# A change to a kernel

A Trainium2 kernel in raw Bass. Each change is traced through the code before it is run; then its result is given, and at the end why.

## The inputs

From the reference program:

~~~python
kernel_name = 'mk_seq_preln_d2_jaxref_r8_2b5cf1'
~~~

The reference program's inputs, by name, type and shape:

~~~text
L0_attn_x: float32 [1, 2048, 128]
L0_attn_wq: float32 [128, 1024]
L0_attn_wk: float32 [128, 1024]
L0_attn_wv: float32 [128, 1024]
L0_attn_wo: float32 [1024, 128]
L0_attn_ws1: float32 [128, 32]
L0_attn_bs1: float32 [32]
L0_attn_ws2: float32 [32, 1]
L0_attn_bs2: float32 [1]
L0_ffn_q_proj_w: float32 [128, 128]
L0_ffn_router_w: float32 [48, 128]
L0_ffn_aux_keys: float32 [512, 128]
L0_ffn_aux_values: float32 [512, 128]
L0_ffn_reliability_mask: float32 [512]
L0_ffn_unc_w1: float32 [32, 128]
L0_ffn_unc_b1: float32 [32]
L0_ffn_unc_w2: float32 [1, 32]
L0_ffn_unc_b2: float32 [1]
L0_ffn_gate_w1: float32 []
L0_ffn_gate_bias: float32 []
L1_attn_Wq: float32 [128, 128]
L1_attn_bq: float32 [128]
L1_attn_Wk: float32 [128, 128]
L1_attn_bk: float32 [128]
L1_attn_Wv: float32 [128, 128]
L1_attn_bv: float32 [128]
L1_attn_Wo: float32 [128, 128]
L1_attn_bo: float32 [128]
L1_ffn_alpha: float32 []
L1_ffn_w_gate: float32 [128, 8]
L1_ffn_b_gate: float32 [8]
L1_ffn_W1m: float32 [128, 512]
L1_ffn_b1m: float32 [512]
L1_ffn_W2m: float32 [512, 128]
L1_ffn_b2m: float32 [128]
L1_ffn_W1e: float32 [8, 128, 512]
L1_ffn_b1e: float32 [8, 512]
L1_ffn_W2e: float32 [8, 512, 128]
L1_ffn_b2e: float32 [8, 128]
~~~

## The kernel

This version passes the check below. Parts that the changes do not touch are left out, as marked.

~~~python
from contextlib import ExitStack
import numpy as np
import concourse.bass as bass
from concourse import mybir
F32 = mybir.dt.float32
BF16 = mybir.dt.bfloat16
U32 = mybir.dt.uint32
ACT = mybir.ActivationFunctionType
ALU = mybir.AluOpType
AX_X = mybir.AxisListType.X
P = 128
N = 2048
D = 128
NT = N // P
BANK = 512
NC = N // BANK
TPB = BANK // P
EPS = 1e-5
H0, HD0, G0 = 16, 64, 32
PAIRS = H0 // 2
WL = P + G0
F32_LOW = -3.4028234663852886e38
MASKED = -1e30
RD, NKEY, UH = 48, 512, 32
H1, HD1 = 16, 8
PARTS = 3
QROWS = PARTS * PARTS * HD1
MROW = QROWS
KROWS = QROWS + PARTS
VCOLS = 32
# ... lines 31 to 35 left out
def ln_block(nc, m, tag, loads=()):
    with ExitStack() as ctx:
# ... lines 38 to 45 left out
        POOL_TILE = TPB - 1
        mv = m.moments[:, :].rearrange("p (t c) -> p t c", c=2)
        @block.sync
        def _(sp):
            for dst, src in loads:
                sp.dma_start(dst, src, allow_slow_non_contiguous=True).then_inc(loaded, 16)
# ... lines 52 to 54 left out
        def _(dve):
# ... lines 56 to 61 left out
            nc.vector.tensor_scalar(m.rstd[:, :], mv[:, :, 1], EPS, None, ALU.add).then_inc(variance_steps, 1)
# ... lines 63 to 65 left out
            for t in range(NT):
                if t % TPB != POOL_TILE:
# ... lines 68 to 70 left out
        def _(pool):
            pool.wait_ge(rstd_ready, 1)
            for t in range(POOL_TILE, NT, TPB):
# ... lines 74 to 76 left out
        def _(act):
            act.wait_ge(variance_steps, 2 * NT + 1)
            nc.scalar.activation(m.std[:, :], m.rstd[:, :], ACT.Sqrt).then_inc(std_ready, 1)
            for c in range(NC):
                act.wait_ge(turned, c + 1)
                nc.scalar.activation(m.xnT[:, c * BANK:(c + 1) * BANK], m.psum[:, c, :], ACT.Copy)
        @block.tensor
        def _(pe):
            for c in range(NC):
                pe.wait_ge(xn_ready, (TPB - 1) * (c + 1))
                pe.wait_ge(xn_pool_ready, c + 1)
                for i in range(TPB):
                    t = TPB * c + i
                    mm = nc.tensor.transpose(m.psum[:, c, i * P:(i + 1) * P], m.xn[:, t * D:(t + 1) * D], m.ident[:, :])
                mm.then_inc(turned, 1)
def setup_block(nc, m, a):
    with ExitStack() as ctx:
        zeroed = ctx.enter_context(nc.semaphore("zeroed"))
        patterned = ctx.enter_context(nc.semaphore("patterned"))
        loaded = ctx.enter_context(nc.semaphore("loaded"))
        block = ctx.enter_context(nc.Block())
        @block.sync
        def _(sp):
            sp.dma_start(m.x[:, :].rearrange("p (t d) -> p t d", d=D),
                         a["L0_attn_x"][0].rearrange("(t p) d -> p t d", p=P)).then_inc(loaded, 16)
            sp.dma_start(m.ws1[:, :], a["L0_attn_ws1"]).then_inc(loaded, 16)
            sp.dma_start(m.bs1[:, :], a["L0_attn_bs1"].rearrange("(p o) -> p o", o=1)).then_inc(loaded, 16)
            sp.dma_start(m.ws2[:, :], a["L0_attn_ws2"]).then_inc(loaded, 16)
            sp.dma_start(m.bs2[:, :], a["L0_attn_bs2"].rearrange("(o c) -> o c", o=1).broadcast_to([P, 1])).then_inc(loaded, 16)
            sp.wait_ge(loaded, 5 * 16)
        @block.gpsimd
# ... lines 108 to 126 stand in the diff
        def sem(name):
# ... lines 128 to 144 stand in the diff
        gate_s = sb("gate_s", [P, 1])
        gate_m = sb("gate_m", [P, 1], U32)
        w_loaded = (sem("w_even_loaded"), sem("w_odd_loaded"))
        wo_loaded = (sem("wo_even_loaded"), sem("wo_odd_loaded"))
        zeroed = sem("zeroed0")
        ws2_spread = sem("ws2_spread")
        token_copied = sem("token_copied")
        score_hidden = sem("score_hidden")
        score_gelu = sem("score_gelu")
        score_ready = sem("score_ready")
        score_saved = sem("score_saved")
        low_ready = sem("low_ready")
        gtok_ready = sem("gtok_ready")
        q_ready, q_saved = sem("q_ready"), sem("q_saved")
# ... lines 159 to 165 stand in the diff
        o_ready, o_saved = sem("o_ready"), sem("o_saved")
        wo_done, y_added = sem("wo_done"), sem("y_added")
        later_loaded = sem("later_loaded")
        block = ctx.enter_context(nc.Block())
# ... lines 170 to 176 stand in the diff
            k = i % NT - LAG
            if i < 0 or k < 0 or i >= ROUND or (i >= NT and not more):
                return None
            return i // NT + 1, k // 3, "qkv"[k % 3]
        @block.sync
        def _(sp):
            def load_w(pair, b):
                for i, w in enumerate((a["L0_attn_wq"], a["L0_attn_wk"], a["L0_attn_wv"])):
                    sp.dma_start(w_cur[:, b, i, :], w[:, bass.ds(pair * P, P)]).then_inc(w_loaded[b], 16)
            def load_wo(pair, b):
# ... lines 187 to 190 left out
            for dst, src in loads:
                sp.dma_start(dst, src, allow_slow_non_contiguous=True).then_inc(later_loaded, 16)
            with sp.Fori(0, LAST) as r:
# ... lines 194 to 196 left out
                for b in range(2):
                    sp.wait_ge(wo_done, r * ROUND + (b + 1) * NT)
# ... lines 199 to 201 left out
        def _(pe):
            nc.tensor.matmul(m.psum[0:UH, J_B, 0:1], m.ws1[:, :], m.xnT[:, 0:1], start=True, stop=True).then_inc(score_hidden, 1)
            pe.wait_ge(score_gelu, 1)
            pe.wait_ge(ws2_spread, 1)
            nc.tensor.matmul(m.psum[:, Y_B, 0:1], ws2r[:, :], gate_h[:, :], start=True, stop=True).then_inc(score_ready, 1)
            pe.wait_ge(gtok_ready, 1)
            def project_globals(b):
                nc.tensor.matmul(gk_ps, w_cur[:, b, 1, :], gtok[:, 0:G0], start=True, stop=True)
                nc.tensor.matmul(gv_ps, gtok[:, :], w_cur[:, b, 2, :], start=True, stop=True).then_inc(g_ready, 1)
            def project(b, c, what, bank):
                if what == "v":
                    for i in range(TPB):
                        t = TPB * c + i
                        mm = nc.tensor.matmul(m.psum[:, bank, i * P:(i + 1) * P], m.xnT[:, t * P:(t + 1) * P],
                                              w_cur[:, b, 2, :], start=True, stop=True)
                    mm.then_inc(v_ready, 1)
                elif what == "q":
                    nc.tensor.matmul(m.psum[:, bank, :], w_cur[:, b, 0, :], m.xnT[:, c * BANK:(c + 1) * BANK],
                                     start=True, stop=True).then_inc(q_ready, 1)
                else:
                    nc.tensor.matmul(m.psum[:, bank, :], w_cur[:, b, 1, :], m.xnT[:, c * BANK:(c + 1) * BANK],
                                     start=True, stop=True).then_inc(k_ready, 1)
            def step(r, i, more=True):
                if i < ROUND or more:
                    b, s = i // NT % 2, i % NT
                    if s == 0:
                        pe.wait_ge(q_saved, r * 2 * NC + (i // NT + 1) * NC)
# ... lines 229 to 238 stand in the diff
                    pe.wait_ge(w_loaded[q % 2], (r + q // 2) * 48 + 48)
                    pe.wait_ge(v_saved, r * 2 * NC + q * NC)
                    project_globals(q % 2)
# ... lines 242 to 267 stand in the diff
                    b = w // NT
                    if w % NT == 0:
                        pe.wait_ge(wo_loaded[b], r * 16 + 16)
                    pe.wait_ge(o_saved, r * ROUND + w + 1)
                    if w % TPB == 0:
                        pe.wait_ge(y_added, r * 2 * NC + w // TPB + 1)
                    nc.tensor.matmul(m.psum[:, Y_B, (w % TPB) * P:(w % TPB + 1) * P],
                                     oT[:, w % 4, :], wo_cur[:, b, :], start=True, stop=True).then_inc(wo_done, 1)
                if job(i, more):
                    q, c, what = job(i, more)
                    if what == "q" and c == 0:
                        pe.wait_ge(g_saved, r * 2 + q + 1)
                    elif what == "q":
                        pe.wait_ge(v_saved, r * 2 * NC + q * NC + c)
                    elif what == "k":
                        pe.wait_ge(q_saved, r * 2 * NC + q * NC + c + 1)
                    else:
                        pe.wait_ge(k_saved, r * 2 * NC + q * NC + c + 1)
                    project(q % 2, c, what, J_B)
            pe.wait_ge(w_loaded[0], 48)
            project_globals(0)
            for c in range(NC):
                if c == 0:
                    pe.wait_ge(g_saved, 1)
                else:
                    pe.wait_ge(q_saved, c)
                project(0, c, "q", J_B)
                if c >= 1:
                    pe.wait_ge(k_saved, c)
# ... lines 297 to 303 stand in the diff
                for i in range(LAG, ROUND + LAG):
                    step(r, i)
            for i in range(LAG, ROUND + LAG):
                step(LAST, i, more=False)
        @block.vector
        def _(dve):
            dve.sem_inc(y_added, 1)
            nc.vector.tensor_scalar(ws2r[:, :], m.ones[0:UH, :], m.ws2[:, 0:1], None, ALU.mult).then_inc(ws2_spread, 1)
            nc.vector.tensor_copy(gtok[:, 0:G0], m.xnT[:, 0:G0]).then_inc(token_copied, 1)
            nc.vector.tensor_copy(gtok[:, G0:2 * G0], m.xnT[:, 0:G0]).then_inc(token_copied, 1)
            dve.wait_ge(score_ready, 1)
            nc.vector.tensor_scalar(gate_s[:, :], m.psum[:, Y_B, 0:1], m.bs2[:, 0:1], None, ALU.add).then_inc(score_saved, 1)
# ... lines 316 to 319 left out
            for j in range(2):
                nc.vector.copy_predicated(gtok[:, j * G0:j * G0 + 1], gate_m[:, :], m.xnT[:, G0:G0 + 1])\
                    .then_inc(*((gtok_ready, 1) if j else (token_copied, 1)))
            def save_globals(r, q):
                b = q % 2
                dve.wait_ge(g_ready, r * 2 + q + 1)
                nc.vector.tensor_copy(kx[:, b, :, P:WL], gk_ps.rearrange("p (o g) -> p o g", o=1).broadcast_to([P, NT, G0]))
                for j in range(2):
                    mm = nc.vector.tensor_copy(gv[j * G0:(j + 1) * G0, b, j * HD0:(j + 1) * HD0],
                                               gv_ps[j * G0:(j + 1) * G0, j * HD0:(j + 1) * HD0])
                mm.then_inc(g_saved, 1)
            def save_keys(r, q, c, bank):
                dve.wait_ge(k_ready, r * 2 * NC + q * NC + c + 1)
                nc.vector.tensor_copy(kx[:, q % 2, TPB * c:TPB * (c + 1), 0:P],
# ... lines 334 to 341 stand in the diff
                    if what == "k":
                        save_keys(r, q, c, J_B)
                    elif what == "v":
# ... lines 345 to 354 stand in the diff
                if job(i, more) and job(i, more)[1:] == (0, "q"):
                    save_globals(r, job(i, more)[0])
                w = i - 1
                if 0 <= w < ROUND or (w >= ROUND and more):
                    dve.wait_ge(exp_ready, r * ROUND + w + 1)
                    nc.vector.reciprocal(rtotal[:, w % 4, :], total[:, w % 4, :]).then_inc(rtotal_ready, 1)
                w = i - 2
                if 0 <= w < ROUND or (w >= ROUND and more):
# ... lines 363 to 382 stand in the diff
                for i in range(LAG, ROUND + LAG):
                    step(r, i)
            for i in range(LAG, ROUND + LAG):
                step(LAST, i, more=False)
        @block.scalar
        def _(act):
            act.wait_ge(score_hidden, 1)
# ... lines 390 to 400 stand in the diff
                if i < ROUND or more:
                    act.wait_ge(max_ready, r * ROUND + i + 1)
# ... lines 403 to 419 stand in the diff
                step(0, i)
            with act.Fori(0, LAST) as r:
                for i in range(LAG, ROUND + LAG):
                    step(r, i)
            for i in range(LAG, ROUND + LAG):
# ... lines 425 to 434 stand in the diff
                    for cols, r in ((slice(0, 2 * P), slice(0, 2)), (slice(2 * P, 2 * WL), slice(2, 4))):
                        prw = pr[:, w % 4, cols].rearrange("p (j c) -> p j c", j=2)
                        rb = rtotal[:, w % 4, r].rearrange("p (j o) -> p j o", o=1).broadcast_to(list(prw.shape))
                        mm = nc.gpsimd.tensor_tensor(prw, prw, rb, ALU.mult)
                    mm.then_inc(probs_ready, 1)
def memory_block(nc, m, a):
    REPLACED = -3e38
    REL_ROW = P // 2
    with ExitStack() as ctx:
        def sb(name, shape, dt=F32):
            return ctx.enter_context(nc.sbuf_tensor(name, shape, dt))
        def sem(name):
            return ctx.enter_context(nc.semaphore(name))
        qyT = sb("qyT", [P, N])
        rqT = sb("rqT", [P, N])
        rkT = sb("rkT", [P, NKEY])
        h1T = sb("h1T", [UH, N])
# ... lines 452 to 456 left out
        sc = sb("sc", [P, 4, NKEY])
# ... lines 458 to 465 left out
        zeroed, one_row, rel_loaded = sem("zeroed1"), sem("one_row"), sem("rel_loaded")
# ... lines 467 to 479 left out
        def _(pe):
            for c in range(NC):
                nc.tensor.matmul(m.psum[:, c, :], m.qpT[:, :], m.xnT[:, c * BANK:(c + 1) * BANK],
                                 start=True, stop=True).then_inc(qy_ready, 1)
            for c in range(NC):
                nc.tensor.matmul(m.psum[0:UH, 4 + c, :], m.uw1T[:, :], m.xnT[:, c * BANK:(c + 1) * BANK],
                                 start=True, stop=True).then_inc(h1_ready, 1)
            for c in range(NC):
                pe.wait_ge(qy_saved, c + 1)
                nc.tensor.matmul(m.psum[0:RD, c, :], m.rwT[:, :], qyT[:, c * BANK:(c + 1) * BANK],
# ... lines 490 to 496 left out
            for s in range(NT + 3):
# ... lines 498 to 502 left out
                if s == 1:
                    for t in range(NT):
                        mm = nc.tensor.matmul(m.psum[:, 5, t:t + 1], h1T[:, t * P:(t + 1) * P], m.uw2T[:, :],
                                              start=True, stop=True)
                    mm.then_inc(learned_ready, 1)
# ... lines 508 to 510 left out
                if 0 <= t < NT:
# ... lines 512 to 514 left out
                    for i in range(NKEY // P):
                        mm = nc.tensor.transpose(m.psum[:, 2 + t % 2, i * P:(i + 1) * P], wt[:, t % 2, i * P:(i + 1) * P],
                                                 m.ident[:, :])
                    mm.then_inc(wT_ready, 1)
                t = s - 3
                if 0 <= t < NT:
# ... lines 521 to 525 left out
                    for i in range(NKEY // P):
                        mm = nc.tensor.matmul(m.psum[:, 6 + t % 2, 0:D], wT[:, t % 2, i * P:(i + 1) * P],
                                              m.av[:, i * D:(i + 1) * D], start=(i == 0), stop=(i == NKEY // P - 1))
                    mm.then_inc(agg_ready, 1)
        @block.sync
        def _(sp):
            sp.wait_ge(zeroed, 2)
            sp.dma_start(rkT[REL_ROW:REL_ROW + 1, :], a["L0_ffn_reliability_mask"].rearrange("(o n) -> o n", o=1)).then_inc(rel_loaded, 16)
        @block.gpsimd
        def _(pool):
            nc.gpsimd.memset(rqT[:, :], 0.0).then_inc(zeroed, 1)
            nc.gpsimd.memset(rkT[:, :], 0.0).then_inc(zeroed, 1)
            pool.wait_ge(zeroed, 2)
            nc.gpsimd.memset(rqT[REL_ROW:REL_ROW + 1, :], 1.0).then_inc(one_row, 1)
            pool.wait_ge(one_row, 1)
            nc.gpsimd.tensor_tensor(m.x[:, :], m.x[:, :], m.xn[:, :], ALU.add).then_inc(x_added, 1)
        @block.vector
        def _(dve):
# ... lines 544 to 548 left out
            dve.wait_ge(zeroed, 2)
            for c in range(NC + 1):
                dve.wait_ge(rq_ready, c + 1)
                if c < NC:
                    nc.vector.tensor_copy(rqT[0:RD, c * BANK:(c + 1) * BANK], m.psum[0:RD, c, :]).then_inc(rq_saved, 1)
                else:
                    nc.vector.tensor_scalar(rkT[0:RD, :], m.psum[0:RD, c, :], RD ** -0.5, None, ALU.mult).then_inc(rq_saved, 1)
            def gates():
                dve.wait_ge(total_ready, 1)
                nc.vector.tensor_scalar(norm[:, :], m.psum[:, 6, 0:1], 1.0 / N, 1e-6, ALU.mult, ALU.add).then_inc(gate_step, 1)
# ... lines 559 to 564 left out
                nc.vector.scalar_tensor_tensor(gate[:, :], learned[:, :], 2.5, logvar[:, :], ALU.mult, ALU.add).then_inc(gate_step, 1)
                dve.wait_ge(gate_step, 4)
                nc.vector.tensor_scalar(gate[:, :], gate[:, :], 0.0, 5.0, ALU.max, ALU.min).then_inc(gate_step, 1)
            for s in range(NT + 4):
                if s < NT:
                    dve.wait_ge(sc_saved, s + 1)
                    nc.vector.max(best[:, s, :], sc[:, s % 4, :]).then_inc(best_ready, 1)
# ... lines 572 to 583 left out
                if s < NT:
# ... lines 585 to 588 left out
                    nc.vector.match_replace(sr[:, s % 2, :], best[:, s, :], sc[:, s % 4, :], REPLACED).then_inc(replaced, 1)
# ... lines 590 to 596 left out
                if 0 <= t < NT:
# ... lines 598 to 601 left out
                    nc.vector.scalar_tensor_tensor(xt, m.psum[:, 6 + t % 2, 0:D], coef[:, t:t + 1], xt,
                                                   ALU.mult, ALU.add).then_inc(y_added, 1)
# ... lines 604 to 606 left out
        def _(act):
            for c in range(NC):
                act.wait_ge(qy_ready, c + 1)
                nc.scalar.activation(qyT[:, c * BANK:(c + 1) * BANK], m.psum[:, c, :], ACT.Copy).then_inc(qy_saved, 1)
            for c in range(NC):
                act.wait_ge(h1_ready, c + 1)
                nc.scalar.activation(h1T[:, c * BANK:(c + 1) * BANK], m.psum[0:UH, 4 + c, :], ACT.Gelu,
# ... lines 614 to 617 left out
            def save_scores(t):
# ... lines 619 to 621 left out
                nc.scalar.activation(sc[:, t % 4, :], m.psum[:, t % 2, :], ACT.Copy).then_inc(sc_saved, 1)
# ... lines 623 to 626 left out
            for s in range(NT + 1):
                if s < NT:
# ... lines 629 to 631 left out
                    nc.scalar.activation(ex[:, s % 2, :], sc[:, s % 4, :], ACT.Exp, bias=nbest[:, s:s + 1]).then_inc(ex_ready, 1)
                if s == 1:
                    act.wait_ge(gate_step, 5)
                    nc.scalar.activation(gate[:, :], gate[:, :], ACT.Sigmoid, scale=m.gw[:, 0:1], bias=m.gb[:, 0:1])\
                        .then_inc(gate_ready, 1)
                t = s - 1
                if 0 <= t < NT:
# ... lines 639 to 641 left out
                    nc.scalar.activation(wT[:, t % 2, :], m.psum[:, 2 + t % 2, :], ACT.Copy).then_inc(wT_saved, 1)
                if s + 2 < NT:
                    save_scores(s + 2)
def project1_block(nc, m, a):
    with ExitStack() as ctx:
        def sb(name, shape, dt=F32):
            return ctx.enter_context(nc.sbuf_tensor(name, shape, dt))
        def sem(name):
            return ctx.enter_context(nc.semaphore(name))
        wsw = sb("wsw", [P, 2, P])
        direct = sb("direct", [P, 2, BANK])
        partner = sb("partner", [P, 2, BANK])
        rot = sb("rot", [P, 2, BANK])
        rest = sb("rest", [P, 2, BANK])
        parts = sb("parts", [P, 2, PARTS, N], BF16)
# ... lines 657 to 659 left out
        v_ready, v_saved = sem("v1_ready"), sem("v1_saved")
# ... lines 661 to 665 left out
        def _(pe):
            pe.wait_ge(swapped, 4)
            for u in range(JOBS):
# ... lines 669 to 671 left out
                rhs = m.xnT[:, c * BANK:(c + 1) * BANK]
                nc.tensor.matmul(m.psum[:, 2 * (u % 3), :], weights[i][:, :], rhs, start=True, stop=True)
                nc.tensor.matmul(m.psum[:, 2 * (u % 3) + 1, :], wsw[:, i, :], rhs, start=True, stop=True).then_inc(qk_ready, 1)
            for c in range(NC):
                if c >= 2:
                    pe.wait_ge(v_saved, c - 1)
                for i in range(TPB):
                    t = c * TPB + i
                    mm = nc.tensor.matmul(m.psum[:, 6 + c % 2, i * P:(i + 1) * P], m.xnT[:, t * P:(t + 1) * P], m.wvT[:, :],
                                          start=True, stop=True)
                mm.then_inc(v_ready, 1)
        @block.vector
        def _(dve):
            for i in range(2):
                src = weights[i][:, :].rearrange("p (f two) -> p f two", two=2)
                dst = wsw[:, i, :].rearrange("p (f two) -> p f two", two=2)
                for k in range(2):
                    nc.vector.tensor_copy(dst[:, :, k], src[:, :, 1 - k]).then_inc(swapped, 1)
            for s in range(JOBS + 1):
                if s < JOBS:
# ... lines 692 to 695 left out
                    cols = slice(c * BANK, (c + 1) * BANK)
                    nc.vector.scalar_tensor_tensor(direct[:, u % 2, :], m.psum[:, 2 * (u % 3), :], biases[i][:, 0:1],
                                                   m.cos[:, cols], ALU.add, ALU.mult)
                    nc.vector.scalar_tensor_tensor(partner[:, u % 2, :], m.psum[:, 2 * (u % 3) + 1, :], biases_sw[i][:, 0:1],
                                                   m.sin[:, cols], ALU.add, ALU.mult).then_inc(partner_ready, 1)
                u = s - 1
                if u >= 0:
# ... lines 703 to 707 left out
                    nc.vector.tensor_tensor(rest[:, u % 2, :], rot[:, u % 2, :], parts[:, i, 0, c * BANK:(c + 1) * BANK],
                                            ALU.subtract).then_inc(rest_ready, 1)
                if s < JOBS:
# ... lines 711 to 713 left out
                    nc.vector.tensor_tensor(rot[:, s % 2, :], direct[:, s % 2, :], partner[:, s % 2, :], ALU.add).then_inc(rot_ready, 1)
            bv = m.bv[:, :].rearrange("p (o d) -> p o d", o=1).broadcast_to([P, TPB, D])
            for c in range(NC):
                dve.wait_ge(v_ready, c + 1)
                nc.vector.tensor_tensor(m.v1[:, c * TPB:(c + 1) * TPB, :],
                                        m.psum[:, 6 + c % 2, :].rearrange("p (t d) -> p t d", d=D), bv, ALU.add).then_inc(v_saved, 1)
        @block.gpsimd
        def _(pool):
            for u in range(JOBS):
                i, c = u // NC, u % NC
                pool.wait_ge(part2, u + 1)
                cols = slice(c * BANK, (c + 1) * BANK)
                nc.gpsimd.tensor_tensor(parts[:, i, 2, cols], rest[:, u % 2, :], parts[:, i, 1, cols], ALU.subtract).then_inc(part3, 1)
        @block.scalar
        def _(act):
            for s in range(JOBS + 1):
                if s < JOBS:
                    i, c = s // NC, s % NC
                    act.wait_ge(rot_ready, s + 1)
                    nc.scalar.activation(parts[:, i, 0, c * BANK:(c + 1) * BANK], rot[:, s % 2, :], ACT.Copy).then_inc(part1, 1)
                u = s - 1
                if u >= 0:
                    i, c = u // NC, u % NC
                    act.wait_ge(rest_ready, u + 1)
                    nc.scalar.activation(parts[:, i, 1, c * BANK:(c + 1) * BANK], rest[:, u % 2, :], ACT.Copy).then_inc(part2, 1)
        @block.sync
        def _(sp):
            for u in range(JOBS):
                i, c = u // NC, u % NC
                cols = slice(c * BANK, (c + 1) * BANK)
# ... lines 744 to 746 left out
def attn1_block(nc, m, a):
    SCALE = HD1 ** -0.5
    HALF = 2 * BANK
    NB = 3
    with ExitStack() as ctx:
        def sb(name, shape, dt=F32):
            return ctx.enter_context(nc.sbuf_tensor(name, shape, dt))
        def sem(name):
            return ctx.enter_context(nc.semaphore(name))
        qf = sb("qf", [KROWS, NB, N], BF16)
        kf = sb("kf", [KROWS, NB, N], BF16)
        vx = sb("vx", [P, NB, NT, VCOLS])
        pb = sb("pb", [P, 2, NC, BANK])
# ... lines 760 to 764 left out
        acc = sb("acc", [P, BANK])
# ... lines 766 to 773 left out
        st_ready, exp_ready, av_done = sem("st_ready"), sem("exp1_ready"), sem("av_done")
# ... lines 775 to 780 left out
        M_B, E_B, A_B, T_B = 0, 4, 6, 7
# ... lines 782 to 789 left out
        def _(sp):
            def load(h, b):
                for j in range(PARTS):
                    rows = slice(j * PARTS * HD1, (j + 1) * PARTS * HD1)
                    k = m.k_parts[j, bass.ds(h * HD1, HD1), :].rearrange("(o d) n -> o d n", o=1)
                    sp.dma_start(qf[rows, b, :], m.q_parts[:, bass.ds(h * HD1, HD1), :]).then_inc(loaded[b], 16)
                    sp.dma_start(kf[rows, b, :], k.broadcast_to([PARTS, HD1, N])).then_inc(loaded[b], 16)
# ... lines 797 to 799 left out
            for b in range(NB):
                load(b, b)
                if b == 0:
                    sp.dma_start(kf[QROWS:KROWS, :, :], m.ones_rows.rearrange("r (o n) -> r o n", o=1)
                                 .broadcast_to([PARTS, NB, N])).then_inc(ones_loaded, 16)
# ... lines 805 to 816 left out
        def _(pe):
            start_counts(pe, rows_ready, nT_ready, st_ready, av_done, accT_ready)
            def rows(g, b, n):
# ... lines 820 to 822 left out
                mm = nc.tensor.matmul(m.psum[:, M_B + (u % 2) * 2 + n % 2, :], qf[0:QROWS, b, t * P:(t + 1) * P],
                                      kf[0:QROWS, b, c * BANK:(c + 1) * BANK], start=True, stop=True)
                if n % 2:
                    mm.then_inc(rows_ready, 1)
            def turn_max(g):
                pe.wait_ge(npart3, START + g + 1)
                pe.wait_ge(att_ready, START + g - 1)
                nc.tensor.transpose(m.psum[:, T_B, 0:P // 2].bitcast(BF16),
                                    nparts[:, :, :].rearrange("p a t -> p (a t)"), m.identb[:, :]).then_inc(nT_ready, 1)
            def turn_sums(h, last):
                pe.wait_ge(acc_saved, START + h + 1)
                pe.wait_ge(nT_saved, START + h + (1 if last else 2))
                for i in range(NC):
                    mm = nc.tensor.transpose(m.psum[:, T_B, i * P:(i + 1) * P], acc[:, i * P:(i + 1) * P], m.ident[:, :])
                mm.then_inc(accT_ready, 1)
            def weigh(h, b, t):
                pe.wait_ge(exp_ready, START + h * UNITS + (t + 1) * NC)
# ... lines 840 to 842 left out
                for c in range(NC):
                    mm = nc.tensor.matmul(m.psum[c * VCOLS:(c + 1) * VCOLS, A_B, :], vx[:, b, t, :], pb[:, t % 2, c, :],
                                          start=(t == 0), stop=(t == NT - 1))
                mm.then_inc(av_done, 1)
            def head(r, b):
# ... lines 848 to 851 left out
                for t in range(NT + 1):
# ... lines 853 to 855 left out
                    for c, beside in enumerate((1, 2, 1, 0)):
# ... lines 857 to 859 left out
                        bank, banks = exp_bank(k, left == 0)
                        pe.wait_ge(exp_ready, START + h * UNITS + k + 1 - banks)
                        nc.tensor.matmul(m.psum[:, bank, :], kf[:, b, t * P:(t + 1) * P],
                                         qf[:, b, c * BANK:(c + 1) * BANK], start=True, stop=True).then_inc(st_ready, 1)
                        for _ in range(beside):
                            if n < UNITS and left >= 1:
                                rows(h + 1, (b + 1) % NB, n)
                            elif n >= UNITS and left >= 2:
                                rows(h + 2, (b + 2) % NB, n - UNITS)
# ... lines 869 to 876 left out
            for n in range(UNITS):
                rows(0, 0, n)
            pe.wait_ge(loaded[1], LOAD)
            for n in range(LEAD):
                if n == 4:
                    turn_max(0)
                rows(1, 1, n)
# ... lines 884 to 889 left out
        def _(dve):
# ... lines 891 to 908 left out
            def save_turned(g):
# ... lines 910 to 912 left out
                nc.vector.tensor_copy(nT[:, :], m.psum[0:PARTS * NT, T_B, 0:P // 2].bitcast(BF16)).then_inc(nT_saved, 1)
            def sums(h):
# ... lines 915 to 918 left out
                turned = m.psum[:, T_B, :].rearrange("p (i j c) -> p i j c", i=TPB, j=NC)
                nc.vector.reciprocal(rsum[:, :].rearrange("p (i j) -> p i j", i=TPB), turned[:, :, :, HD1]).then_inc(rsum_ready, 1)
                dve.wait_ge(rsum_ready, START + h + 1)
                rb = rsum[:, :].rearrange("p (i j o) -> p i j o", i=TPB, o=1).broadcast_to([P, TPB, NC, HD1])
                dst = m.att[:, :, bass.ds(h * HD1, HD1)].rearrange("p (j i) d -> p i j d", i=TPB)
# ... lines 924 to 947 left out
        def _(act):
            start_counts(act, exp_ready)
            def head(h, last=False):
                for k in range(UNITS):
# ... lines 952 to 955 left out
                    nc.scalar.activation(pb[:, t % 2, c, :], m.psum[:, exp_bank(k, last)[0], :], ACT.Exp, scale=SCALE).then_inc(exp_ready, 1)
# ... lines 957 to 978 left out
def output1_block(nc, m, a):
    with ExitStack() as ctx:
        def sem(name):
            return ctx.enter_context(nc.semaphore(name))
        attT = ctx.enter_context(nc.sbuf_tensor("attT", [P, N], F32))
# ... lines 984 to 987 left out
        def _(pool):
            bo = m.bo[:, :].rearrange("p (o d) -> p o d", o=1).broadcast_to([P, NT, D])
            x = m.x[:, :].rearrange("p (t d) -> p t d", d=D)
            nc.gpsimd.tensor_tensor(x, x, bo, ALU.add).then_inc(biased, 1)
        @block.tensor
        def _(pe):
            for c in range(NC):
                for i in range(TPB):
                    mm = nc.tensor.transpose(m.psum[:, c, i * P:(i + 1) * P], m.att[:, c * TPB + i, :], m.ident[:, :])
                mm.then_inc(attT_ready, 1)
            for c in range(NC):
                pe.wait_ge(attT_saved, c + 1)
                for i in range(TPB):
                    t = c * TPB + i
                    mm = nc.tensor.matmul(m.psum[:, 4 + c, i * P:(i + 1) * P], attT[:, t * P:(t + 1) * P], m.woT[:, :],
                                          start=True, stop=True)
                mm.then_inc(o_ready, 1)
        @block.scalar
        def _(act):
            for c in range(NC):
                act.wait_ge(attT_ready, c + 1)
                nc.scalar.activation(attT[:, c * BANK:(c + 1) * BANK], m.psum[:, c, :], ACT.Copy).then_inc(attT_saved, 1)
        @block.vector
        def _(dve):
            dve.wait_ge(biased, 1)
            for c in range(NC):
                dve.wait_ge(o_ready, c + 1)
                xc = m.x[:, c * BANK:(c + 1) * BANK]
                nc.vector.tensor_tensor(xc, xc, m.psum[:, 4 + c, :], ALU.add).then_inc(x_added, 1)
# ... lines 1017 to 1019 left out
def experts_block(nc, m, a):
    K = NETS * HT
    with ExitStack() as ctx:
        def sb(name, shape, dt=F32):
            return ctx.enter_context(nc.sbuf_tensor(name, shape, dt))
        def sem(name):
            return ctx.enter_context(nc.semaphore(name))
# ... lines 1027 to 1029 left out
        hT = sb("hT", [P, K, BANK])
# ... lines 1031 to 1050 left out
        def _(sp):
            sp.wait_ge(chosen_ready, 1)
            for i in range(2):
                e = sp.value_load(chosen[0:1, i:i + 1], min_val=0, max_val=NE - 1)
                one = bass.ds(e, 1)
                for dst, src in network(m, 1 + i, a["L1_ffn_W1e"][one].rearrange("o d h -> (o d) h"),
                                        a["L1_ffn_W2e"][one].rearrange("o h d -> (o h) d"),
                                        a["L1_ffn_b1e"][one].rearrange("o h -> (o h)"), a["L1_ffn_b2e"][one, :]):
                    sp.dma_start(dst, src, allow_slow_non_contiguous=True).then_inc(expert_loaded[i], 16)
        @block.vector
        def _(dve):
# ... lines 1062 to 1067 left out
            chain(nc.vector.tensor_reduce(mean[:, :], m.xnT[:, :], AX_X, ALU.add))
            nc.vector.tensor_scalar(mean[:, :], mean[:, :], 1.0 / N, None, ALU.mult).then_inc(cf_ready, 1)
            dve.wait_ge(logits_ready, 1)
            chain(nc.vector.tensor_tensor(lg[:, :], m.psum[0:1, 6, 0:NE], m.bg[:, :], ALU.add))
# ... lines 1072 to 1078 left out
            chain(nc.vector.tensor_tensor(nlg[:, :], top[:, 0:1], top[:, 1:2], ALU.add))
            chain(nc.vector.reciprocal(nlg[:, :], nlg[:, :]))
            chain(nc.vector.tensor_scalar(al[:, 1:2], al[:, 0:1], -1.0, 1.0, ALU.mult, ALU.add))
# ... lines 1082 to 1091 left out
            for i in range(1, NETS):
                dve.wait_ge(b2_step, i)
                nc.vector.scalar_tensor_tensor(b2s[:, :], b2[:, i, :], cfb[:, i:i + 1], b2s[:, :], ALU.mult, ALU.add).then_inc(b2_step, 1)
            dve.wait_ge(b2_added, 1)
            dve.wait_ge(y_main_ready, 1)
            nc.vector.tensor_tensor(m.x[:, 0:BANK], m.x[:, 0:BANK], m.psum[:, 5, :], ALU.add).then_inc(y_main_added, 1)
            dve.wait_ge(y_main_added, 1)
            with dve.Fori(0, NC) as c:
                dve.wait_ge(y_ready, START + c + 1)
                xc = m.x[:, bass.ds(c * BANK, BANK)]
                nc.vector.tensor_tensor(xc, xc, m.psum[:, 4, :], ALU.add).then_inc(y_added, 1)
        @block.gpsimd
        def _(pool):
            pool.wait_ge(b2_step, NETS)
            x = m.x[:, :].rearrange("p (t d) -> p t d", d=D)
            nc.gpsimd.tensor_tensor(x, x, b2s[:, :].rearrange("p (o d) -> p o d", o=1).broadcast_to([P, NT, D]),
                                    ALU.add).then_inc(b2_added, 1)
        @block.scalar
        def _(act):
            act.sem_inc(h_saved, START)
            act.wait_ge(step, 3)
            nc.scalar.activation(pw[:, :], lg[:, :], ACT.Exp, bias=nlg[:, 0:1], accum_out=psum_1[:, :]).then_inc(exp_done, 1)
# ... lines 1114 to 1124 left out
        def _(pe):
            pe.sem_inc(h_ready, START)
            pe.sem_inc(y_ready, START)
            def hidden(c, i):
                for k in range(i * HT, (i + 1) * HT):
                    pe.wait_ge(h_saved, START + c * K + max(k - 3, 0))
                    nc.tensor.matmul(m.psum[:, k % 4, :], w1[:, i, k % HT * P:(k % HT + 1) * P], m.xnT[:, bass.ds(c * BANK, BANK)],
                                     start=True, stop=True).then_inc(h_ready, 1)
            def outputs(c, first, end, bank, ready):
                for j in range(TPB):
                    for k in range(first, end):
                        if j == 0:
                            pe.wait_ge(h_saved, START + c * K + k + 1)
                        mm = nc.tensor.matmul(m.psum[:, bank, j * P:(j + 1) * P], hT[:, k, j * P:(j + 1) * P],
                                              w2s[:, k // HT, k % HT, :], start=(k == first), stop=(k == end - 1))
                mm.then_inc(ready, 1)
# ... lines 1141 to 1166 left out
def build(nc, a, out):
    with ExitStack() as ctx:
        def sb(name, shape, dt=F32):
            return ctx.enter_context(nc.sbuf_tensor(name, shape, dt))
        m = Memory()
        m.x = sb("x", [P, NT * D])
        m.xn = sb("xn", [P, NT * D])
        m.xnT = sb("xnT", [P, N])
        m.stats = sb("stats", [P, NT * 6])
        m.moments = sb("moments", [P, NT * 2])
        m.std = sb("std", [P, NT])
        m.rstd = sb("rstd", [P, NT])
# ... lines 1179 to 1185 stand in the diff
        m.bs2 = sb("bs2", [P, 1])
        m.psum = ctx.enter_context(nc.psum_tensor("psum", [P, 8, BANK], F32))
        setup_block(nc, m, a)
        ln_block(nc, m, "ln0")
        def row(ap):
            return ap.rearrange("(o d) -> o d", o=1)
        def column(ap):
            return ap.rearrange("(p o) -> p o", o=1)
        m.qpT, m.rwT, m.akT = sb("qpT", [P, P]), sb("rwT", [P, RD]), sb("akT", [P, NKEY])
        m.av = sb("av", [P, NKEY // P * D])
# ... lines 1196 to 1200 left out
        m.cos, m.sin = sb("cos", [P, N]), sb("sin", [P, N])
        freq = (1.0 / np.float32(10000.0) ** (np.arange(0, HD1, 2, dtype=np.float32) / HD1)).astype(np.float32)
        angle = np.arange(N, dtype=np.float32)[None, :] * np.repeat(freq, 2)[:, None]
# ... lines 1204 to 1214 left out
        for dst, src in ((m.bqs, a["L1_attn_bq"]), (m.bks, a["L1_attn_bk"])):
            for k in range(2):
                loads.append((dst[k:P:2, :], src.rearrange("(f two) -> two f", two=2)[1 - k].rearrange("(p o) -> p o", o=1)))
# ... lines 1218 to 1221 left out
        with ExitStack() as layer:
            def lb(name, shape, dt=F32):
                return layer.enter_context(nc.sbuf_tensor(name, shape, dt))
            m.v1, m.att = lb("v1", [P, NT, D]), lb("att", [P, NT, D])
            m.q_parts = nc.dram_tensor("q_parts", [PARTS, P, N], BF16, kind="Internal").ap()
            m.k_parts = nc.dram_tensor("k_parts", [PARTS, P, N], BF16, kind="Internal").ap()
            m.ones_rows = nc.inline_tensor(np.ones((PARTS, N), mybir.dt.np(BF16)), "ones_rows").ap()
# ... lines 1229 to 1232 left out
        with ExitStack() as layer:
            def lb(name, shape, dt=F32):
                return layer.enter_context(nc.sbuf_tensor(name, shape, dt))
# ... lines 1236 to 1251 left out
def kernel(**inputs):
# ... lines 1253 to 1267 left out
    out = nc.dram_tensor("out_0", (1, N, D), F32, kind="ExternalOutput").ap()
# ... lines 1269 to 1271 left out
~~~

## The check

Each version is built for the chip and then run in the instruction-level simulator with its race detector on. The run must end, and the outputs must be finite and agree with the reference within bounds. A version can fail by a data race, a semaphore race, a deadlock, NaN or inf, wrong values, a read of memory that it has not written, or a refusal by the build. The simulator fills memory that was never written with NaN and refuses most reads of bytes that still belong to an earlier tile. The race detector takes semaphore waits and drains, with what follows from them, as order. Queue order serves between TensorE's matmuls and transposes, except in the row-tile case below; on another engine it does not order a compute instruction's write after an earlier compute instruction's read, whatever the distance. It also counts as data races, when nothing orders them, two engines on one PSUM bank and 32-partition quadrant, reads included; two matmuls from different row tiles of one tiling mode into one bank and quadrant; and two Pool instructions in which different Q7 cores both read or both write the same 16 partitions, the cores being counted from each operand's start partition. A wait on an engine's compute instruction covers its earlier compute instructions. Most reads of SBUF or PSUM bytes last written under another tensor's name are refused, padding included.

## Change 1, to the kernel above

~~~diff
--- before.py
+++ after.py
@@ -108,19 +108,26 @@
         def _(pool):
             nc.gpsimd.memset(m.ident[:, :], 0.0).then_inc(zeroed, 1)
             nc.gpsimd.memset(m.identb[:, :], 0.0).then_inc(zeroed, 1)
-            nc.gpsimd.memset(m.mask[:, :], 0.0).then_inc(zeroed, 1)
+            nc.gpsimd.memset(m.split_ident[:, :, :], 0.0).then_inc(zeroed, 1)
+            nc.gpsimd.memset(m.split_mask[:, :, :], 0.0).then_inc(zeroed, 1)
             nc.gpsimd.memset(m.ones[:, :], 1.0).then_inc(zeroed, 1)
-            pool.wait_ge(zeroed, 4)
+            pool.wait_ge(zeroed, 5)
             nc.gpsimd.affine_select(out=m.ident[:, :], in_=m.ident[:, :], compare_op=ALU.not_equal, fill=1.0,
                                     base=0, pattern=[[-1, P]], channel_multiplier=1).then_inc(patterned, 1)
             nc.gpsimd.affine_select(out=m.identb[:, :], in_=m.identb[:, :], compare_op=ALU.not_equal, fill=1.0,
                                     base=0, pattern=[[-1, P]], channel_multiplier=1).then_inc(patterned, 1)
-            for j in range(2):
-                w = m.mask[:, j * WL:j * WL + P]
-                nc.gpsimd.affine_select(out=w, in_=w, compare_op=ALU.is_ge, fill=MASKED,
-                                        base=0, pattern=[[-1, P]], channel_multiplier=1).then_inc(patterned, 1)
+            for part in range(2):
+                for g0 in (0, P // 2):
+                    rows = slice(g0, g0 + P // 2)
+                    pool.wait_ge(patterned, 2 + 2 * (2 * part + g0 // (P // 2)))
+                    i, w = m.split_ident[rows, part, :], m.split_mask[rows, part, :]
+                    nc.gpsimd.affine_select(out=i, in_=i, compare_op=ALU.not_equal, fill=1.0,
+                                            base=part * P // 2, pattern=[[-1, P]], channel_multiplier=1).then_inc(patterned, 1)
+                    nc.gpsimd.affine_select(out=w, in_=w, compare_op=ALU.is_ge, fill=MASKED,
+                                            base=part * P // 2, pattern=[[-1, P]], channel_multiplier=1).then_inc(patterned, 1)
 def attn0_block(nc, m, a, loads):
     SCALE = HD0 ** -0.5
+    TW = 3 * P
     with ExitStack() as ctx:
         def sb(name, shape, dt=F32):
             return ctx.enter_context(nc.sbuf_tensor(name, shape, dt))
@@ -128,17 +135,16 @@
             return ctx.enter_context(nc.semaphore(name))
         w_cur = sb("w_cur", [P, 2, 3, P])
         wo_cur = sb("wo_cur", [P, 2, D])
-        qz = sb("qz", [P, 2, 2, N])
+        qs = sb("qs", [P, 2, N])
         kx = sb("kx", [P, 2, NT, WL])
-        v = sb("v0", [P, 2, NT, P])
-        gv = sb("gv", [2 * G0, 2, P])
+        vz = sb("vz", [P, 2, 2, NT, P])
+        gv = sb("gv", [P, 2, P])
         gtok = sb("gtok", [P, 2 * G0])
-        sm = sb("sm", [P, 4, 2 * WL])
-        pr = sb("pr", [P, 4, 2 * WL])
+        pr = sb("pr", [P, 4, TW])
         nmax = sb("nmax", [P, 4, 4])
         total = sb("total", [P, 4, 4])
         rtotal = sb("rtotal", [P, 4, 4])
-        pt = sb("pt", [P, 2, 3 * P])
+        pt = sb("pt", [P, 2, TW])
         oT = sb("oT", [P, 4, P])
         ws2r = sb("ws2r", [UH, P])
         gate_h = sb("gate_h", [UH, 1])
@@ -159,7 +165,7 @@
         k_ready, k_saved = sem("k_ready"), sem("k_saved")
         v_ready, v_saved = sem("v_ready"), sem("v_saved")
         g_ready, g_saved = sem("g_ready"), sem("g_saved")
-        scores_ready, masked = sem("scores_ready"), sem("masked")
+        scores_ready = sem("scores_ready")
         max_ready, exp_ready = sem("max_ready"), sem("exp_ready")
         rtotal_ready, probs_ready = sem("rtotal_ready"), sem("probs_ready")
         pt_ready, pt_saved = sem("pt_ready"), sem("pt_saved")
@@ -170,7 +176,7 @@
         ROUND = 2 * NT
         LAG = 4
         LAST = PAIRS // 2 - 1
-        S_B, T_B, O_B, Y_B, J_B = 0, 2, 4, 6, 7
+        S_B, T_B, O_B, Y_B, J_B = 0, 4, 5, 6, 7
         gk_ps = m.psum[:, J_B, 0:G0]
         gv_ps = m.psum[0:2 * G0, J_B, P:2 * P]
         def job(i, more):
@@ -229,10 +235,16 @@
                         pe.wait_ge(k_saved, r * 2 * NC + (i // NT + 1) * NC)
                         pe.wait_ge(g_saved, r * 2 + i // NT + 1)
                     if i >= 2:
-                        pe.wait_ge(masked, r * ROUND + i - 1)
+                        pe.wait_ge(exp_ready, r * ROUND + i - 1)
+                    half = [slice(j * HD0, (j + 1) * HD0) for j in range(2)]
+                    bank = S_B + i % 2 * 2
                     for j in range(2):
-                        mm = nc.tensor.matmul(m.psum[:, S_B + i % 2, j * WL:(j + 1) * WL],
-                                              qz[:, b, j, s * P:(s + 1) * P], kx[:, b, s, :], start=True, stop=True)
+                        nc.tensor.matmul(m.psum[:, bank + j, 0:WL], qs[half[j], b, s * P:(s + 1) * P], kx[half[j], b, s, :],
+                                         start=True, stop=False)
+                    for part in range(2):
+                        for j in range(2):
+                            mm = nc.tensor.matmul(m.psum[:, bank + j, 0:P], m.split_ident[half[j], part, :],
+                                                  m.split_mask[half[j], part, :], start=False, stop=(part == 1))
                     mm.then_inc(scores_ready, 1)
                 if job(i, more) and job(i, more)[1:] == (0, "q"):
                     q = job(i, more)[0]
@@ -242,26 +254,25 @@
                 w = i - 2
                 if 0 <= w < ROUND or (w >= ROUND and more):
                     pe.wait_ge(probs_ready, r * ROUND + w + 1)
-                    if w >= 2:
-                        pe.wait_ge(pt_saved, r * ROUND + w - 1)
-                    for j in range(2):
-                        nc.tensor.transpose(m.psum[:, T_B + w % 2, j * P:(j + 1) * P], pr[:, w % 4, j * P:(j + 1) * P],
-                                            m.ident[:, :])
-                    nc.tensor.transpose(m.psum[0:2 * G0, T_B + w % 2, 2 * P:3 * P], pr[:, w % 4, 2 * P:2 * WL],
-                                        m.ident[:, :]).then_inc(pt_ready, 1)
+                    if w >= 1:
+                        pe.wait_ge(pt_saved, r * ROUND + w)
+                    for j in range(3):
+                        mm = nc.tensor.transpose(m.psum[:, T_B, j * P:(j + 1) * P], pr[:, w % 4, j * P:(j + 1) * P],
+                                                 m.ident[:, :])
+                    mm.then_inc(pt_ready, 1)
                 w = i - 3
                 if 0 <= w < ROUND or (w >= ROUND and more):
                     b, s = w // NT % 2, w % NT
                     if s == 0:
                         pe.wait_ge(v_saved, r * 2 * NC + (w // NT + 1) * NC)
                     pe.wait_ge(pt_saved, r * ROUND + w + 1)
-                    if w >= 2:
-                        pe.wait_ge(o_saved, r * ROUND + w - 1)
-                    ob = m.psum[:, O_B + w % 2, 0:P]
-                    nc.tensor.matmul(ob, gv[:, b, :], pt[0:2 * G0, w % 2, 2 * P:3 * P], start=True, stop=False)
+                    if w >= 1:
+                        pe.wait_ge(o_saved, r * ROUND + w)
+                    ob = m.psum[:, O_B, 0:P]
+                    nc.tensor.matmul(ob, gv[:, b, :], pt[:, w % 2, 2 * P:3 * P], start=True, stop=False)
                     for j in range(2):
-                        mm = nc.tensor.matmul(ob[j * HD0:(j + 1) * HD0, :], v[:, b, s, j * HD0:(j + 1) * HD0],
-                                              pt[:, w % 2, j * P:(j + 1) * P], start=False, stop=True)
+                        mm = nc.tensor.matmul(ob, vz[:, b, j, s, :], pt[:, w % 2, j * P:(j + 1) * P],
+                                              start=False, stop=(j == 1))
                     mm.then_inc(o_ready, 1)
                 w = i - LAG
                 if 0 <= w < ROUND:
@@ -297,7 +308,7 @@
                 project(0, c, "k", Y_B)
                 if c >= 1:
                     pe.wait_ge(v_saved, c)
-                project(0, c, "v", O_B + 1)
+                project(0, c, "v", O_B)
             for i in range(LAG):
                 step(0, i)
             with pe.Fori(0, LAST) as r:
@@ -334,8 +345,11 @@
                                       m.psum[:, bank, :].rearrange("p (t k) -> p t k", t=TPB)).then_inc(k_saved, 1)
             def save_values(r, q, c, bank):
                 dve.wait_ge(v_ready, r * 2 * NC + q * NC + c + 1)
-                nc.vector.tensor_copy(v[:, q % 2, TPB * c:TPB * (c + 1), :],
-                                      m.psum[:, bank, :].rearrange("p (t k) -> p t k", t=TPB)).then_inc(v_saved, 1)
+                src = m.psum[:, bank, :].rearrange("p (t k) -> p t k", t=TPB)
+                for j in range(2):
+                    h = slice(j * HD0, (j + 1) * HD0)
+                    mm = nc.vector.tensor_copy(vz[:, q % 2, j, TPB * c:TPB * (c + 1), h], src[:, :, h])
+                mm.then_inc(v_saved, 1)
             def step(r, i, more=True):
                 if job(i - 1, more):
                     q, c, what = job(i - 1, more)
@@ -345,10 +359,9 @@
                         save_values(r, q, c, J_B)
                 if i < ROUND or more:
                     dve.wait_ge(scores_ready, r * ROUND + i + 1)
-                    nc.vector.tensor_tensor(sm[:, i % 4, :], m.psum[:, S_B + i % 2, 0:2 * WL], m.mask[:, :],
-                                            ALU.add).then_inc(masked, 1)
-                    dve.wait_ge(masked, r * ROUND + i + 1)
-                    smw = sm[:, i % 4, :].rearrange("p (j c) -> p j c", j=2)
+                    if i >= 4:
+                        dve.wait_ge(exp_ready, r * ROUND + i - 3)
+                    smw = m.psum[:, S_B + i % 2 * 2:S_B + i % 2 * 2 + 2, :]
                     nc.vector.tensor_reduce(nmax[:, i % 4, 0:2], smw[:, :, 0:P], AX_X, ALU.max, negate=True)
                     nc.vector.tensor_reduce(nmax[:, i % 4, 2:4], smw[:, :, P:WL], AX_X, ALU.max,
                                             negate=True).then_inc(max_ready, 1)
@@ -363,20 +376,18 @@
                     dve.wait_ge(pt_ready, r * ROUND + w + 1)
                     if w >= 2:
                         dve.wait_ge(o_ready, r * ROUND + w - 1)
-                    nc.vector.tensor_copy(pt[:, w % 2, 0:2 * P], m.psum[:, T_B + w % 2, 0:2 * P])
-                    nc.vector.tensor_copy(pt[0:2 * G0, w % 2, 2 * P:3 * P],
-                                          m.psum[0:2 * G0, T_B + w % 2, 2 * P:3 * P]).then_inc(pt_saved, 1)
+                    nc.vector.tensor_copy(pt[:, w % 2, :], m.psum[:, T_B, 0:TW]).then_inc(pt_saved, 1)
                 if i % TPB == TPB - 1 and i > LAG:
                     g = i // TPB - 1
                     dve.wait_ge(wo_done, r * ROUND + TPB * (g + 1))
                     dve.wait_ge(y_added, r * 2 * NC + g + 1)
                     xg = m.x[:, g % NC * BANK:(g % NC + 1) * BANK]
                     nc.vector.tensor_tensor(xg, xg, m.psum[:, Y_B, :], ALU.add).then_inc(y_added, 1)
-            dve.wait_ge(zeroed, 5)
+            dve.wait_ge(zeroed, 1)
             save_globals(0, 0)
             for c in range(NC):
                 save_keys(0, 0, c, Y_B)
-                save_values(0, 0, c, O_B + 1)
+                save_values(0, 0, c, O_B)
             for i in range(LAG):
                 step(0, i)
             with dve.Fori(0, LAST) as r:
@@ -390,11 +401,8 @@
             nc.scalar.activation(gate_h[:, :], m.psum[0:UH, J_B, 0:1], ACT.Gelu, bias=m.bs1[:, 0:1]).then_inc(score_gelu, 1)
             def save_queries(r, q, c):
                 act.wait_ge(q_ready, r * 2 * NC + q * NC + c + 1)
-                for j in range(2):
-                    h = slice(j * HD0, (j + 1) * HD0)
-                    mm = nc.scalar.activation(qz[h, q % 2, j, c * BANK:(c + 1) * BANK], m.psum[h, J_B, :],
-                                              ACT.Copy, scale=SCALE)
-                mm.then_inc(q_saved, 1)
+                nc.scalar.activation(qs[:, q % 2, c * BANK:(c + 1) * BANK], m.psum[:, J_B, :],
+                                     ACT.Copy, scale=SCALE).then_inc(q_saved, 1)
             def step(r, i, more=True):
                 if job(i - 1, more) and job(i - 1, more)[2] == "q":
                     save_queries(r, job(i - 1, more)[0], job(i - 1, more)[1])
@@ -403,17 +411,17 @@
                     if i >= 4:
                         act.wait_ge(pt_ready, r * ROUND + i - 3)
                     for j in range(2):
-                        nc.scalar.activation(pr[:, i % 4, j * P:(j + 1) * P], sm[:, i % 4, j * WL:j * WL + P], ACT.Exp,
+                        sc = m.psum[:, S_B + i % 2 * 2 + j, :]
+                        nc.scalar.activation(pr[:, i % 4, j * P:(j + 1) * P], sc[:, 0:P], ACT.Exp,
                                              bias=nmax[:, i % 4, j:j + 1], accum_out=total[:, i % 4, j:j + 1])
                         mm = nc.scalar.activation(pr[:, i % 4, 2 * P + j * G0:2 * P + (j + 1) * G0],
-                                                  sm[:, i % 4, j * WL + P:(j + 1) * WL], ACT.Exp,
+                                                  sc[:, P:WL], ACT.Exp,
                                                   bias=nmax[:, i % 4, 2 + j:3 + j], accum_out=total[:, i % 4, 2 + j:3 + j])
                     mm.then_inc(exp_ready, 1)
                 w = i - 3
                 if 0 <= w < ROUND or (w >= ROUND and more):
                     act.wait_ge(o_ready, r * ROUND + w + 1)
-                    nc.scalar.activation(oT[:, w % 4, :], m.psum[:, O_B + w % 2, 0:P], ACT.Copy).then_inc(o_saved, 1)
-            act.wait_ge(zeroed, 5)
+                    nc.scalar.activation(oT[:, w % 4, :], m.psum[:, O_B, 0:P], ACT.Copy).then_inc(o_saved, 1)
             for c in range(NC):
                 save_queries(0, 0, c)
             for i in range(LAG):
@@ -425,10 +433,12 @@
                 step(LAST, i, more=False)
         @block.gpsimd
         def _(pool):
-            for b in range(2):
-                nc.gpsimd.memset(qz[HD0:P, b, 0, :], 0.0).then_inc(zeroed, 1)
-                nc.gpsimd.memset(qz[0:HD0, b, 1, :], 0.0).then_inc(zeroed, 1)
             nc.gpsimd.memset(gv[:, :, :], 0.0).then_inc(zeroed, 1)
+            for j in range(2):
+                other = slice((1 - j) * HD0, (2 - j) * HD0)
+                nc.gpsimd.memset(vz[:, :, j, :, other], 0.0).then_inc(zeroed, 1)
+            nc.gpsimd.memset(pr[:, :, 2 * WL:TW], 0.0).then_inc(zeroed, 1)
+            pool.wait_ge(zeroed, 4)
             with pool.Fori(0, PAIRS) as p:
                 for w in range(NT):
                     pool.wait_ge(rtotal_ready, p * NT + w + 1)
@@ -1179,7 +1189,8 @@
         m.ident = sb("ident", [P, P])
         m.identb = sb("identb", [P, P], BF16)
         m.ones = sb("ones", [P, P])
-        m.mask = sb("mask", [P, 2 * WL])
+        m.split_ident = sb("split_ident", [P, 2, P], BF16)
+        m.split_mask = sb("split_mask", [P, 2, P], BF16)
         m.ws1 = sb("ws1", [P, UH])
         m.bs1 = sb("bs1", [UH, 1])
         m.ws2 = sb("ws2", [UH, 1])
~~~

### Trace

1. Hunks in diff order.
 - Setup: `m.mask` goes; bf16 `split_ident` and `split_mask` are zeroed and patterned in 64-row halves; `zeroed` 4 becomes 5; new waits on `patterned`; `TW = 384`.
 - Buffers: `qz` to `qs`, `v0` to `vz`, `gv` to 128 rows, `sm` dropped, `pr` widened to 384 columns.
 - `masked` dropped; banks become S 0-3, T 4, O 5, Y 6, J 7.
 - PE scores: 64-row matmuls, with the mask accumulated by identity matmuls.
 - PE transposes: three full ones, one T bank. AV: full-width matmuls, one O bank.
 - Prologue "v" bank `O_B`.
 - DVE: `save_values` split by head, maxima read from PSUM, one `pt` copy, `zeroed` wait 5 becomes 1.
 - ACT: one `qs` write, Exp from PSUM, no `zeroed` wait.
 - Pool: new memsets, wait for 4.
 - `build`: two new tensors for `mask`.

2. Setup counts. The memsets of `ident`, `identb`, `split_ident`, `split_mask` and `ones` make 5, matching `pool.wait_ge(zeroed, 5)`. The waits on `patterned` are 2, 4, 6 and 8 for (part, g0) = (0,0), (0,64), (1,0), (1,64). Two increments precede the first and two come from each trip, so each wait covers every earlier select. Could a select starting at row 64 put core 0 on rows another core is writing? Each trip waits for the earlier ones; the two selects inside a trip have the same rows and so the same cores. Closed.

3. Mask value. For `part` and relative row p, the identity has 1 at column 64·part+p, and the mask has -1e30 where 64·part+p-k < 0. The product summed over p, then over the parts, puts -1e30 at (q, k) for k > q and zero elsewhere. Each half of the rows holds a full copy, one for each head. bf16 rounds -1e30 slightly, which Exp does not notice. The causal mask is the one that `m.mask` held.

4. PE scores. `m.psum[:, bank + j, 0:WL]` has `start=True`; the two parts then add on columns 0:128 of the same bank. With i even the banks are 0 (head 0) and 1 (head 1); with i odd, 2 and 3. Do two row tiles meet in one bank? Rows `half[0]` always go to banks 0 and 2, rows `half[1]` to 1 and 3, and no other matmul in the printed attention block uses 0-3. So each bank has one row tile and queue order serves. The start clears one whole bank, which holds only that head, so no other group's bits are lost. Both operands of each matmul are of one dtype (fp32, then bf16), at partitions 0 or 64.

5. Columns 128:160 get `stop=False` and no later matmul. Can that harm the reader? The Trainium skill (PSUM) states that `last_mm` has no observable effect and that a synchronised read of a partial sum is allowed. The data there is complete after the first matmul. Closed as far as hardware goes.

6. Reuse of S banks. PE at i waits `exp_ready >= r*ROUND + i - 1`, which is window i-2's Exp, the previous user of that pair. That Exp waited for `max_ready`, so the DVE reads are ordered too. For i=2 the value is 1; for i=35 in a round it is r·32+34. While ACT reads pair i, PE writes the other pair. DVE finishes both reductions of i before ACT starts on i. `scores_ready` is on the last matmul (head 1); MATMULs complete in program order according to the TensorE page, so head 0 is covered as well.

7. `nmax` slot i%4 is rewritten by DVE; its last reader is the Exp of i-4. `dve.wait_ge(exp_ready, r * ROUND + i - 3)` covers exactly that. The `smw` view is [128, 2, 512], and the reductions give [128, 2] each. A single instruction may read several PSUM banks. `total` slots: ACT at i waits `pt_ready` i-3, which follows Pool, which follows the reciprocal of i-4.

8. T bank. Transposes w wait `pt_saved >= r*ROUND + w`: copy w-1 is done. The copy to `pt[w%2]` waits `o_ready` w-1, so AV w-2 has read the slot. All 128 rows and 384 columns of the bank are written by the three transposes, so the full copy reads written bytes.

9. AV. `ob` is [128, 128]. `gv` rows 64-127 are zero and meet zero rows of `pt` (from `pr` columns 320:384). `vz[.., j, ..]` is zero outside head j's columns, so the sum has the old value. The three matmuls are all 128 rows and one group. O reuse: `o_saved >= w` means ACT has read w-1.

10. Bank 5 in the prologue: `project(0, c, "v", O_B)` shares bank 5 with AV 0. AV 0 waits `v_saved >= 4`, after DVE has read the last chunk. Closed by `if s == 0`.

11. Single buffers: can PE lock? At step i, transposes i-2 need copy i-3, which DVE does in its step i-1. That step needs scores i-1, Exp i-2 and transposes i-3, all from step i-1 or before. AV i-3 needs `o_saved` i-3, from ACT step i-1, which needs `max_ready` i, from DVE step i-1. DVE's `wo_done` at i=7 is 4, from PE step 7's w=3, whose needs are likewise earlier steps. PE's scores at i need the Exp of i-2. No cycle. Final steps with `more=False` drop the same terms on each engine.

12. Zeroing. Pool order is `gv`, `vz` twice, `pr`: 4 increments. DVE waits 1, which is `gv`, before `save_globals` overwrites part of it. Does anything read `vz` or `pr` zeros without an order? PE transposes after `probs_ready`, and Pool increments that only after `pool.wait_ge(zeroed, 4)`. PE's AV comes after that wait, so zero halves of `vz` and `gv` are covered. DVE writes `vz` columns `h`, Pool the other 64; ACT writes `pr` columns 0:320, Pool 320:384: disjoint bytes, so no order is needed. Pool memsets all start at partition 0, so cores keep their own rows.

13. Cross-pair reuse. `qs[q%2]` is written in ACT after `q_ready` of a projection that PE runs after the last scores of pair q-2. `vz` is written after `v_ready`; the first "v" job is projected at i%16 = 6, while the last AV of pair q-2 is at i%16 = 2. Both are covered by waits on PE. The first scores wait for `q_saved`, 4 for pair 0, and `save_queries` still increments once a chunk.

14. Space per partition: `qz` to `qs` saves 16384 bytes and `vz` adds 16384; `sm` saves 5120, `pr` adds 1024, the mask tensors go from 1280 to 1024. The total falls. `m.mask` has no remaining printed reader; left-out lines cannot be checked.

15. Weighing. No fault was found. The riskiest new accesses are PE's reads of the `vz` and `pr` zeros, closed by Pool's wait for 4 before `probs_ready`, and the S banks shared by three engines, closed by `exp_ready` at i-1. What remains open is the columns without a stop. The forecast is that the version passes.

Verdict before the run: it passes the check (chance of passing: 84 in 100).

### Result

The version passed the check. It also gave the right result on a Trainium2 chip.

## Why change 1 passed

A near version failed with a data race:

~~~text
RaceCondition: Serialization hazard (Pool instruction with Q7 core 4 reading SBUF partitions 64-79 then Pool instruction with Q7 core 0 reading SBUF partitions 64-79): the earlier instruction is Pool instruction #12 and engine Pool is only synchronized with Pool instructions through #9 when the current instruction issues; two Q7 cores both reading, or both writing, the same 16 SBUF partitions at the same time can corrupt data and hang the Pool engine (seen on trn2 hardware). Make the Pool engine wait for the earlier instruction's completion before it issues the current one.
Earlier instruction:
[cut]
~~~

From that version to this one:

~~~diff
--- before.py
+++ after.py
@@ -120,4 +120,5 @@
                 for g0 in (0, P // 2):
                     rows = slice(g0, g0 + P // 2)
+                    pool.wait_ge(patterned, 2 + 2 * (2 * part + g0 // (P // 2)))
                     i, w = m.split_ident[rows, part, :], m.split_mask[rows, part, :]
                     nc.gpsimd.affine_select(out=i, in_=i, compare_op=ALU.not_equal, fill=1.0,
~~~

The place most easily broken is the setup queue on Pool. The selects on `m.ident` and `m.identb` cover 128 rows from partition 0, so core 4 serves partitions 64-79. The selects on `rows` with `g0 = 64` start at partition 64, so core 0 serves those same partitions. They are different tensors, but the hazard concerns partitions. The rule comes from the message and the check: two Q7 cores both reading, or both writing, the same 16 partitions need an order. The Trainium skill (GPSIMD) adds that consecutive Pool instructions are no barrier between cores.

The near version differs only by lacking `pool.wait_ge(patterned, 2 + 2 * (2 * part + g0 // (P // 2)))`. Its message has core 4, then core 0, reading partitions 64-79, with Pool synchronized only through #9. The pair is one of the two 128-row selects and a select at `g0 = 64`: the memsets take no input, and a half-height select reaches only cores 0-3, so only a 128-row select puts core 4 on partitions 64-79 as a reader.

In this version the first trip waits for 2, so both full selects have finished before any split select; the later trips wait for 4, 6 and 8. The half-height selects use cores 0-3 on rows 0-63 or 64-127, so by the counting rule they do not put two cores on one group among themselves. Step 6's `exp_ready` wait at i-1 and step 12's wait for 4 close the other main risks.

The trace in hindsight. The forecast was right. Step 2 decided it: it counted the five `zeroed` increments and the `patterned` waits 2, 4, 6, 8, and asked about a select starting at row 64. It spoke of writing, while the message shows reading; the same wait covers both. Step 15 ranked the zeros and the S banks as riskiest and left this place out.

The pass settles for the simulator the open columns of step 5 and the single T and O banks of steps 8 to 11; the right result on the chip is a separate run. Step 14 rested partly on left-out lines for readers of `m.mask`.

To carry over. When a change adds Pool instructions that start at a partition other than 0 after ones that start at 0, count each operand's Q7 cores from its start partition and look for a completion wait between them, even when the tensors differ.
